# Decoder layer: PSUM placement of the transposed row maxima and its bank bookkeeping on the Tensor and Scalar engines

A Trainium2 kernel in raw Bass, reviewed for correctness before it was run.

## The reference

~~~python
import numpy as np
import jax
import jax.numpy as jnp
def _softmax(x, axis=-1):
    return jax.nn.softmax(x, axis=axis)
def _gelu(x):
    return jax.nn.gelu(x, approximate=True)
def _silu(x):
    return jax.nn.silu(x)
def _sigmoid(x):
    return jax.nn.sigmoid(x)
def _layernorm(x, axis=-1, eps=1e-05):
    m = jnp.mean(x, axis=axis, keepdims=True)
    v = jnp.var(x, axis=axis, keepdims=True)
    return (x - m) / jnp.sqrt(v + eps)
def _scatter_add(tgt, idx, src, axis=0):
    return tgt.at[idx].add(src)
def _segment_sum(src, seg, n):
    return jax.ops.segment_sum(src, seg, n)
kernel_name = 'mk_decoder_preln_d1_seqx_r8_9c7a1d'
def setup_inputs(seed: int=0):
    np.random.seed(seed)
    _w = jnp.asarray
    def _rec_inputs():
        import jax
        import jax.numpy as jnp
        _rk = jax.random.key(seed)
        x = -0.0002928 + 1 * jax.random.normal(jax.random.fold_in(_rk, 1), (4, 512, 128), jnp.float32)
        _lenS = 512 - jax.random.randint(jax.random.fold_in(_rk, 7), (4,), 0, max(1, 512 // 4) + 1, jnp.int32)
        _lenS2 = 32 - jax.random.randint(jax.random.fold_in(_rk, 8), (4,), 0, max(1, 32 // 4) + 1, jnp.int32)
        _ctx_768P = jax.random.normal(jax.random.fold_in(_rk, 11), (4, 16, 96), jnp.float32)
        _ctx_768c = jax.random.dirichlet(jax.random.fold_in(_rk, 511), 0.3 * jnp.ones((16,), jnp.float32), (4, 32))
        _ctx_768t = jnp.einsum('bsk,bkd->bsd', _ctx_768c, _ctx_768P)
        _ctx_768t = _ctx_768t * jax.lax.rsqrt(jnp.mean(jnp.square(_ctx_768t)) + 1e-12) * 0.953939
        ctx_768 = 2.09791e-05 + 1.00001 * (_ctx_768t + 0.3 * jax.random.normal(jax.random.fold_in(_rk, 611), (4, 32, 96), jnp.float32))
        return (x, ctx_768)
    x, ctx_768 = _rec_inputs()
    def _L0_attn_setup():
        import jax, jax.numpy as jnp
        import numpy as np
        D_MODEL = 128
        N_HEADS = 16
        HEAD_DIM = D_MODEL // N_HEADS
        KV_LATENT = 32
        LN_EPS = 1e-05
        def apply_rope(x):
            b, h, t, d = x.shape
            half = d // 2
            pos = jnp.arange(t, dtype=x.dtype)[:, None]
            inv_freq = 1.0 / 10000.0 ** (jnp.arange(half, dtype=x.dtype) / half)
            angles = pos * inv_freq[None, :]
            sin = jnp.sin(angles)[None, None]
            cos = jnp.cos(angles)[None, None]
            x1, x2 = (x[..., :half], x[..., half:])
            return jnp.concatenate([x1 * cos - x2 * sin, x1 * sin + x2 * cos], axis=-1)
        key = jax.random.key(seed)
        ks = jax.random.split(key, 6)
        d, L = (D_MODEL, KV_LATENT)
        s = 1.0 / np.sqrt(d)
        sl = 1.0 / np.sqrt(L)
        return {'x': jax.random.normal(ks[0], (2, 256, d), dtype=jnp.float32), 'W_q': jax.random.uniform(ks[1], (d, d), jnp.float32, -s, s), 'W_dkv': jax.random.uniform(ks[2], (d, L), jnp.float32, -s, s), 'W_uk': jax.random.uniform(ks[3], (L, d), jnp.float32, -sl, sl), 'W_uv': jax.random.uniform(ks[4], (L, d), jnp.float32, -sl, sl), 'W_o': jax.random.uniform(ks[5], (d, d), jnp.float32, -s, s), 'ln_gamma': jnp.ones((L,), jnp.float32), 'ln_beta': jnp.zeros((L,), jnp.float32)}
    _L0_attn_all = _L0_attn_setup()
    _L0_attn_in = {k: v for k, v in _L0_attn_all.items() if k in ('W_q', 'W_dkv', 'W_uk', 'W_uv', 'W_o', 'ln_gamma', 'ln_beta')}
    del _L0_attn_all
    def _L0_xattn_setup():
        import jax, jax.numpy as jnp
        import numpy as np
        H = 8
        D = 64
        SCALE = D ** (-0.5)
        key = jax.random.key(seed)
        ks = jax.random.split(key, 7)
        B, Nq, Nkv = (2, 256, 256)
        Cq, Ck, I = (128, 96, H * D)
        return {'x': jax.random.normal(ks[0], (B, Nq, Cq), jnp.float32), 'context': jax.random.normal(ks[1], (B, Nkv, Ck), jnp.float32), 'Wq': jax.random.normal(ks[2], (Cq, I), jnp.float32) * Cq ** (-0.5), 'Wk': jax.random.normal(ks[3], (Ck, I), jnp.float32) * Ck ** (-0.5), 'Wv': jax.random.normal(ks[4], (Ck, I), jnp.float32) * Ck ** (-0.5), 'Wo': jax.random.normal(ks[5], (I, Cq), jnp.float32) * I ** (-0.5), 'bo': jnp.zeros((Cq,), jnp.float32)}
    _L0_xattn_all = _L0_xattn_setup()
    _L0_xattn_in = {k: v for k, v in _L0_xattn_all.items() if k in ('Wq', 'Wk', 'Wv', 'Wo', 'bo')}
    del _L0_xattn_all
    def _L0_ffn_setup():
        import jax, jax.numpy as jnp
        import numpy as np
        BLOCK = 16
        _GRID = jnp.array([0.0, 0.5, 1.0, 1.5, 2.0, 3.0, 4.0, 6.0], dtype=jnp.float32)
        _MID = jnp.array([0.25, 0.75, 1.25, 1.75, 2.5, 3.5, 5.0], dtype=jnp.float32)
        def fp4_quant_dequant(x):
            shape = x.shape
            xb = x.reshape(shape[:-1] + (shape[-1] // BLOCK, BLOCK))
            scale = jnp.max(jnp.abs(xb), axis=-1, keepdims=True) / 6.0
            scale = jnp.maximum(scale, jnp.float32(1e-12))
            xn = xb / scale
            idx = jnp.searchsorted(_MID, jnp.abs(xn))
            q = _GRID[idx] * jnp.sign(xn) * scale
            return q.reshape(shape)
        def fp4_linear(x, w):
            xq = fp4_quant_dequant(x)
            wq = fp4_quant_dequant(w)
            return jnp.einsum('bsk,nk->bsn', xq, wq)
        key = jax.random.key(seed)
        k1, k2, k3, k4 = jax.random.split(key, 4)
        H, I = (128, 352)
        x = jax.random.normal(k1, (4, 512, H), dtype=jnp.float32)
        w_gate = jax.random.normal(k2, (I, H), dtype=jnp.float32) * 0.02
        w_up = jax.random.normal(k3, (I, H), dtype=jnp.float32) * 0.02
        w_down = jax.random.normal(k4, (H, I), dtype=jnp.float32) * 0.02
        return {'x': x, 'w_gate': w_gate, 'w_up': w_up, 'w_down': w_down}
    _L0_ffn_all = _L0_ffn_setup()
    _L0_ffn_in = {k: v for k, v in _L0_ffn_all.items() if k in ('w_gate', 'w_up', 'w_down')}
    del _L0_ffn_all
    return {'x': x, 'ctx_768': ctx_768, 'L0_attn_W_q': _L0_attn_in['W_q'], 'L0_attn_W_dkv': _L0_attn_in['W_dkv'], 'L0_attn_W_uk': _L0_attn_in['W_uk'], 'L0_attn_W_uv': _L0_attn_in['W_uv'], 'L0_attn_W_o': _L0_attn_in['W_o'], 'L0_attn_ln_gamma': _L0_attn_in['ln_gamma'], 'L0_attn_ln_beta': _L0_attn_in['ln_beta'], 'L0_xattn_Wq': _L0_xattn_in['Wq'], 'L0_xattn_Wk': _L0_xattn_in['Wk'], 'L0_xattn_Wv': _L0_xattn_in['Wv'], 'L0_xattn_Wo': _L0_xattn_in['Wo'], 'L0_xattn_bo': _L0_xattn_in['bo'], 'L0_ffn_w_gate': _L0_ffn_in['w_gate'], 'L0_ffn_w_up': _L0_ffn_in['w_up'], 'L0_ffn_w_down': _L0_ffn_in['w_down']}
def reference(x, ctx_768, L0_attn_W_q, L0_attn_W_dkv, L0_attn_W_uk, L0_attn_W_uv, L0_attn_W_o, L0_attn_ln_gamma, L0_attn_ln_beta, L0_xattn_Wq, L0_xattn_Wk, L0_xattn_Wv, L0_xattn_Wo, L0_xattn_bo, L0_ffn_w_gate, L0_ffn_w_up, L0_ffn_w_down):
    import jax
    import jax.numpy as jnp
    def _L0_attn_ref(x, W_q, W_dkv, W_uk, W_uv, W_o, ln_gamma, ln_beta):
        import jax, jax.numpy as jnp
        import numpy as np
        D_MODEL = 128
        N_HEADS = 16
        HEAD_DIM = D_MODEL // N_HEADS
        KV_LATENT = 32
        LN_EPS = 1e-05
        def apply_rope(x):
            b, h, t, d = x.shape
            half = d // 2
            pos = jnp.arange(t, dtype=x.dtype)[:, None]
            inv_freq = 1.0 / 10000.0 ** (jnp.arange(half, dtype=x.dtype) / half)
            angles = pos * inv_freq[None, :]
            sin = jnp.sin(angles)[None, None]
            cos = jnp.cos(angles)[None, None]
            x1, x2 = (x[..., :half], x[..., half:])
            return jnp.concatenate([x1 * cos - x2 * sin, x1 * sin + x2 * cos], axis=-1)
        b, t, _ = x.shape
        q = (x @ W_q).reshape(b, t, N_HEADS, HEAD_DIM).transpose(0, 2, 1, 3)
        lat = x @ W_dkv
        mu = jnp.mean(lat, axis=-1, keepdims=True)
        var = jnp.mean(jnp.square(lat - mu), axis=-1, keepdims=True)
        lat = (lat - mu) * jax.lax.rsqrt(var + LN_EPS) * ln_gamma + ln_beta
        k = (lat @ W_uk).reshape(b, t, N_HEADS, HEAD_DIM).transpose(0, 2, 1, 3)
        v = (lat @ W_uv).reshape(b, t, N_HEADS, HEAD_DIM).transpose(0, 2, 1, 3)
        q = apply_rope(q)
        k = apply_rope(k)
        scores = jnp.einsum('bhqd,bhkd->bhqk', q, k) / jnp.sqrt(jnp.float32(HEAD_DIM))
        causal = jnp.tril(jnp.ones((t, t), dtype=bool))
        scores = jnp.where(causal[None, None], scores, -jnp.inf)
        attn = jax.nn.softmax(scores, axis=-1)
        out = jnp.einsum('bhqk,bhkd->bhqd', attn, v)
        out = out.transpose(0, 2, 1, 3).reshape(b, t, D_MODEL)
        return out @ W_o
    def _L0_xattn_ref(x, context, Wq, Wk, Wv, Wo, bo):
        import jax, jax.numpy as jnp
        import numpy as np
        H = 8
        D = 64
        SCALE = D ** (-0.5)
        B, Nq, _ = x.shape
        Nkv = context.shape[1]
        q = (x @ Wq).reshape(B, Nq, H, D)
        k = (context @ Wk).reshape(B, Nkv, H, D)
        v = (context @ Wv).reshape(B, Nkv, H, D)
        sim = jnp.einsum('bihd,bjhd->bhij', q, k) * SCALE
        attn = jax.nn.softmax(sim, axis=-1)
        out = jnp.einsum('bhij,bjhd->bihd', attn, v).reshape(B, Nq, H * D)
        return out @ Wo + bo
    def _L0_ffn_ref(x, w_gate, w_up, w_down):
        import jax, jax.numpy as jnp
        import numpy as np
        BLOCK = 16
        _GRID = jnp.array([0.0, 0.5, 1.0, 1.5, 2.0, 3.0, 4.0, 6.0], dtype=jnp.float32)
        _MID = jnp.array([0.25, 0.75, 1.25, 1.75, 2.5, 3.5, 5.0], dtype=jnp.float32)
        def fp4_quant_dequant(x):
            shape = x.shape
            xb = x.reshape(shape[:-1] + (shape[-1] // BLOCK, BLOCK))
            scale = jnp.max(jnp.abs(xb), axis=-1, keepdims=True) / 6.0
            scale = jnp.maximum(scale, jnp.float32(1e-12))
            xn = xb / scale
            idx = jnp.searchsorted(_MID, jnp.abs(xn))
            q = _GRID[idx] * jnp.sign(xn) * scale
            return q.reshape(shape)
        def fp4_linear(x, w):
            xq = fp4_quant_dequant(x)
            wq = fp4_quant_dequant(w)
            return jnp.einsum('bsk,nk->bsn', xq, wq)
        gate = fp4_linear(x, w_gate)
        y = fp4_linear(x, w_up)
        h = jax.nn.silu(gate) * y
        return fp4_linear(h, w_down)
    x = x + _L0_attn_ref(_layernorm(x, axis=-1), L0_attn_W_q, L0_attn_W_dkv, L0_attn_W_uk, L0_attn_W_uv, L0_attn_W_o, L0_attn_ln_gamma, L0_attn_ln_beta)
    x = x + _L0_xattn_ref(_layernorm(x, axis=-1), ctx_768, L0_xattn_Wq, L0_xattn_Wk, L0_xattn_Wv, L0_xattn_Wo, L0_xattn_bo)
    x = x + _L0_ffn_ref(_layernorm(x, axis=-1), L0_ffn_w_gate, L0_ffn_w_up, L0_ffn_w_down)
    return x
_drawn_inputs = setup_inputs
def setup_inputs(seed=0):
    import zlib
    import numpy as np
    out = dict(_drawn_inputs(seed))
    spreads = {'L0_attn_ln_gamma': (1.0, 0.6), 'L0_attn_ln_beta': (0.0, 0.1), 'L0_xattn_bo': (0.0, 0.1)}
    factors = {'L0_attn_W_q': 2.886,
     'L0_attn_W_uk': 2.991,
     'L0_ffn_w_gate': 6.585,
     'L0_ffn_w_up': 6.374,
     'L0_ffn_w_down': 6.398}
    for name, (base, spread) in spreads.items():
        noise = np.random.default_rng([zlib.crc32(name.encode()), seed]).standard_normal(out[name].shape)
        drawn = base * np.exp(spread * noise) if base else spread * noise
        out[name] = jnp.asarray(drawn.astype(out[name].dtype))
    for name, factor in factors.items():
        out[name] = (out[name] * factor).astype(out[name].dtype)
    return out
~~~

## The kernel before

This version passed the check below.

Parts that the change does not touch are left out, as marked.

~~~python
import concourse.bass as bass
from concourse import mybir
from contextlib import ExitStack
B, S, DM = 4, 512, 128
P = 128
NT = S // P
H, HD = 16, 8
LAT = 32
NG, GH = 4, 4
XH, XD, XK, CW = 8, 64, 32, 96
XI = XH * XD
FF = 352
BLK = 16
FFB = FF // BLK
WALL = 3 * P + 3 * P + FF
R = 4
RX = R + 1
G2 = 2
EPS = 1e-5
SCALE = float(HD) ** -0.5
XSCALE = float(XD) ** -0.5
ROUND = 1.5 * 2.0 ** 22
BIT_DOWN = 1.0 - 2.0 ** -24
GRID = 2.0 ** 22
SIXTH_UP = (1.0 + 2.0 ** -23) / 6.0
NEG = -1.0e30
SPLIT = 6 * HD
Q_PARTS = [(0, 3), (0, 2), (0, 1)]
K_PARTS = [(0, 0, 0), (1, 1), (2,)]
MX_BANK, PV_BANK = 4, 7
ORDERS = [[(0, 0), (0, 1), (1, 0), (1, 1), (2, 0), (2, 1), (3, 0), (3, 1)],
          [(3, 0), (2, 0), (3, 1), (2, 1), (1, 0), (0, 0), (1, 1), (0, 1)],
          [(3, 0), (2, 0), (1, 0), (3, 1), (0, 0), (2, 1), (1, 1), (0, 1)],
          [(3, 0), (3, 1), (2, 0), (2, 1), (1, 0), (1, 1), (0, 0), (0, 1)]]
SUBS = [(b, i, half) for b in range(B) for i, half in ORDERS[b]]
NSUB = len(SUBS)
HH = H // 2
NSTACK = 3
PAIRS = [1, 2, 4, 4]
def before(counts):
    return [sum(counts[:n]) for n in range(len(counts) + 1)]
MAXES = before([2 * PAIRS[i] for _, i, _ in SUBS])
SCORES = before([i + 1 for _, i, _ in SUBS])
FIRST_OF = [min(u for u, (_, _, half) in enumerate(SUBS) if SUBS[u][0] == b and half == h) for b in range(B) for h in range(2)]
LAST_OF = [max(u for u, (_, _, half) in enumerate(SUBS) if SUBS[u][0] == b and half == h) for b in range(B) for h in range(2)]
ROWS = sorted((max(u for u, sub in enumerate(SUBS) if sub[:2] == (b, t)) + 1, t) for b in range(B) for t in range(NT))
ROW_READY, ROW_TILE = [u for u, _ in ROWS], [t for _, t in ROWS]
T = 100
LAST = (B - 1) * NT
SPACE = RX * 3 * P + R * (6 * P + 3 * XH * XK + 3 * FF + 3 * P)
HALF = 64
TWO_MINUS_ONES = -(1.0 + 0xBF80 * 2.0 ** -23)
SUB_AT = [0, 20, 40, 80, 120, 180, 240, 320, 400, 480, 540, 620, 680, 720, 740, 780, 800, 880, 940, 980, 1060, 1080, 1140, 1180, 1200, 1280, 1360, 1420, 1480, 1520, 1560, 1580]
PAIR_AT = {0: [-105], 1: [-105, -85], 2: [-105, -90, -75, -60], 3: [-105, -85, -65, -45]}
MAX_AT = {0: [-104, -103], 1: [-104, -103, -84, -83], 2: [-104, -103, -89, -88, -74, -73, -59, -58], 3: [-104, -103, -84, -83, -64, -63, -44, -43]}
PARTS_AT = {0: [-82, -80], 1: [-62, -60], 2: [-42, -40], 3: [-22, -20]}
TURN_AT = {0: [-78], 1: [-58], 2: [-38], 3: [-18]}
NROWS_AT = {0: [-77], 1: [-57], 2: [-37], 3: [-17]}
PLACE_AT = {0: [-76], 1: [-56], 2: [-36], 3: [-16]}
SCORE_AT = {0: [0], 1: [0, 20], 2: [0, 20, 40], 3: [0, 20, 40, 60]}
EXP_AT = {0: [1], 1: [1, 21], 2: [1, 21, 41], 3: [1, 21, 41, 61]}
MASK_AT = {0: [4], 1: [4], 2: [4], 3: [4]}
VALUE_AT = {0: [30, 34, 40, 41, 42, 43], 1: [50, 54, 60, 61, 62, 63], 2: [70, 74, 80, 81, 82, 83], 3: [90, 94, 100, 101, 102, 103]}
PROJECT_AT = {"stats": 0, "mv": 1, "var": 2, "rstd": 3, "shift": 5, "xn": 20, "xnT_mm": 30, "xnT": 31, "lat_mm": 40, "lat": 41,
# ... lines 65 to 75 left out
ROW_AT = {"attT_mm": 20, "attT": 21, "o_mm": 40, "x1": 41, "stats2": 42, "mv2": 43, "var2": 50, "rstd2": 51, "xn2T_mm": 90, "xn2T": 91, "sim": 110, "xmax": 111, "xsh": 112, "xexp": 120, "xden": 130,
# ... lines 77 to 81 left out
ROW_AT_END = dict(ROW_AT)
ROW_FIRST = [66, 146, 266, 426, 646, 706, 806, 831, 1086, 1166, 1206, 1231, 1386, 1506, 1586, 1626]
SET_UP_AT = [-328, -318, -308, -298, -288, -278, -268, -258, -228, -218, -208]
WEIGHT_AT = {"va0": -415, "va1": -414, "sorted": -413, "clear": -400, "max": -340, "scale": -338, "recip": -336, "norm": -334,
             "exp": -300, "clamp": -298, "sum": -296, "round": -280, "dq": -278, "bias": -218, "centred": -216, "vwosum": -217}
START, END = -T * (NG + 1), T * (4 * B + 6)
def decoder_layer(nc, x, ctx_768, L0_attn_W_q, L0_attn_W_dkv, L0_attn_W_uk, L0_attn_W_uv, L0_attn_W_o,
# ... lines 89 to 91 left out
    ALU, ACT, AX = mybir.AluOpType, mybir.ActivationFunctionType, mybir.AxisListType
    parts_dram = nc.dram_tensor("parts_dram", (2, 6, H * HD, S), bf16).ap()
    ctx = ExitStack()
    with ctx:
        def sb(name, shape, dt=f32):
            return ctx.enter_context(nc.sbuf_tensor(name, shape, dt))
        def pb(name, cols=512, dt=f32):
            return ctx.enter_context(nc.psum_tensor(name, [P, cols], dt))
# ... lines 100 to 118 left out
        def sem(name):
            return ctx.enter_context(nc.semaphore(name))
# ... lines 121 to 177 left out
        parts = sb("parts", [P, 2, 3, S], bf16)
        qs = sb("qs", [P, NSTACK * HH // 2, S], bf16)
        ks = sb("ks", [P, NSTACK * HH // 2, S], bf16)
        va = sb("va", [P, NT, H, 32])
        rmax = sb("rmax", [P, G2, 2, HH // 2])
        nparts = sb("nparts", [P, G2, 2, 2, HH // 2], bf16)
        nrows = sb("nrows", [2 * HH, G2, P], bf16)
        probs = [sb(f"probs{i}", [P, NT, HH, P]) for i in range(G2)]
        oT = sb("oT", [P, G2, 2 * P])
        rsum = sb("rsum", [P, G2, HH])
        att = sb("att", [P, G2, NT, H, HD])
        attT = late([P, R, P])
        x1 = late([P, RX, DM])
# ... lines 191 to 200 left out
        xprob = late([P, R, XH * XK])
        xprobT = late([P, RX, 2 * P])
        mv3 = sb("mv3", [P, R])
        var3 = sb("var3", [P, R])
        rstd3 = sb("rstd3", [P, R])
        x2c = late([P, R, DM])
        squares = sb("squares", [P, DM], bf16)
        scalex = sb("scalex", [P, R, DM // BLK])
        recipx = sb("recipx", [P, R, DM // BLK])
        truex = sb("truex", [P, R, DM // BLK])
        normx = late([P, R, DM])
        expx = sb("expx", [P, R, DM], bf16)
        exph = sb("exph", [P, R, FF], bf16)
        dqx = late([P, R, DM])
        dqxT = late([P, R, P])
        tanh = late([P, R, FF])
        gated = late([P, R, FF])
        hid = late([P, R, FF])
        scaleh = sb("scaleh", [P, R, FFB])
        reciph = sb("reciph", [P, R, FFB])
        dqhT = late([P, R, 3 * P])
        outr = sb("outr", [P, NT, DM])
        st2 = pb("st2", 1024)
        stp = [st2[:, 0:512], st2[:, 512:1024]]
        mxp = [pb(f"mxp{i}") for i in range(3)]
        pvp = pb("pvp")
        misc = [pb(f"misc{i}") for i in range(2)]
        banks = misc + stp + mxp + [pvp]
        def bank_of(k, side):
            return side if k < B * NT - 2 else MX_BANK + k % 2
        names = """vwosum_d centred_d truex_d bias_d shift1_d shiftl_d centre_ready va_ready consts_ready ones_ready cross_ready zeros_ready attn_w_loaded ffn_w_loaded xattn_w_loaded
            w_sorted w_max w_scale w_recip w_norm w_clamp w_exp w_sum w_round w_dq w_tr w_evac
            set_mm set_evac stats1_d mv1_d var1_d rstd1_d xn_d xnT_mm xnT_d lat_mm lat_d statsl_d mvl_d varl_d
            rstdl_d latn_d latT_mm latT_d rope_mm cos_d swapped_d turned_d roped_d high_d rest_d mid_d low_d v_mm va_d
            parts_stored0 parts_stored1 q_half0 q_half1 k_half0 k_half1
            mx_mm rmax_d nhigh_d nlow_d nrows_mm nrows_d nrows_placed0 nrows_placed1 st_mm probs_d masked_d pv_mm oT_d
            oTT_mm rsum_d att_d attT_mm attT_d o_mm x1_d stats2_d mv2_d var2_d rstd2_d xn2T_mm xn2T_d
            sim_mm xmax_d xsh_d xexp_d xden_d xrden_d xprob_d xprobT_mm xprobT_d xo_mm x2_d
            mv3_d var3_d rstd3_d maxx_d scalex_d recipx_d normx_d expx_d sumx_d roundx_d dqx_d
            dqxT_mm dqxT_d gate_mm tanh_d gated_d up_mm hid_d maxh_d scaleh_d reciph_d normh_d exph_d
            sumh_d roundh_d dqh_d dqhT_mm dqhT_d down_mm outr_d""".split()
        s = {n: sem(n) for n in names}
        x_loaded = [sem(f"x_loaded{b}") for b in range(B)]
        stored = [sem(f"stored{t}") for t in range(NT)]
        def wait(eng, name, value):
            if not isinstance(value, int):
                eng.wait_ge(s[name], value)
                eng.nop(nofuse=True)
            elif value > 0:
                eng.wait_ge(s[name], value)
        def stack_of(b, half):
            return (2 * b + half) % NSTACK * HH // 2
        def key_tile(u, n):
            return SUBS[u][1] if n == 0 else n - 1
        def blocks(ap):
# ... lines 256 to 274 left out
        def by_tick(steps):
# ... lines 276 to 278 left out
            return due
        due_slots = {name: by_tick((SUB_AT[u] + at, (u, n)) for u in range(NSUB) for n, at in enumerate(table[SUBS[u][1]]))
                     for name, table in (("pair", PAIR_AT), ("max", MAX_AT), ("parts", PARTS_AT), ("turn", TURN_AT),
                                         ("nrows", NROWS_AT), ("place", PLACE_AT), ("score", SCORE_AT),
                                         ("exp", EXP_AT), ("mask", MASK_AT), ("value", VALUE_AT))}
        due_rows = by_tick((ROW_FIRST[k] + at, (k, step)) for k in range(B * NT)
# ... lines 285 to 289 left out
        def _(sp):
# ... lines 291 to 306 left out
            def load_stacks(b, half):
                h = 2 * b + half
                if h >= NSTACK:
                    wait(sp, "st_mm", SCORES[LAST_OF[h - NSTACK] + 1])
                if b == 0:
                    wait(sp, "ones_ready", 2)
# ... lines 313 to 319 left out
            def place_max(u):
                wait(sp, "nrows_d", u + 1)
                b, i, half = SUBS[u]
                c = stack_of(b, half)
                for r in range(2):
                    sp.dma_start(qs[HALF * r + SPLIT:HALF * r + SPLIT + 2, c:c + HH // 2, i * P:(i + 1) * P],
                                 nrows[HH * r:HH * r + HH, u % G2, :]).then_inc(s["nrows_placed" + str(u % 2)], 16)
            def store(k):
                wait(sp, "outr_d", k + 1)
# ... lines 329 to 364 left out
        def _(pool):
# ... lines 366 to 380 left out
            pool.wait_ge(s["consts_ready"], 2)
            g.tensor_scalar(centre[:, :], ident[:, :], 1.0 / DM, None, ALU.subtract).then_inc(s["centre_ready"], 1)
            def variance(mv, var, name, sl, n):
                wait(pool, "mv" + name, n + 1)
                g.tensor_scalar(var[:, sl], mv[:, sl, 1], EPS, None, ALU.add).then_inc(s["var" + name], 1)
            def deviation(var, rstd, name, sl, n):
                wait(pool, "var" + name, n + 1)
                g.tensor_tensor(rstd[:, sl], var[:, sl], halfneg[:, sl], ALU.pow).then_inc(s["rstd" + name], 1)
            def mask_probs(u):
                wait(pool, "probs_d", SCORES[u] + 1)
                m = probs[u % G2][:, SUBS[u][1], :, :]
                g.affine_select(out=m, in_=m, compare_op=ALU.is_ge, fill=0.0, base=0, pattern=[[0, HH], [1, P]],
# ... lines 393 to 460 left out
            def weights(step):
                if step == "bias":
                    pool.wait_ge(s["set_evac"], 8)
                    pool.wait_ge(s["xattn_w_loaded"], 16 * 6)
                    g.tensor_scalar(bo[:, :], bo[:, :], 1.0 / XH, None, ALU.mult).then_inc(s["bias_d"], 1)
                    pool.wait_ge(s["bias_d"], 1)
                    products = vwo[:, :, :, :].rearrange("p c b n -> p (c b) n")
                    g.tensor_tensor(products, products, bo[:, :].unsqueeze(1).to_broadcast([P, 2 * B, DM]), ALU.add)\
                        .then_inc(s["bias_d"], 1)
                if step == "centred":
                    pool.wait_ge(s["bias_d"], 2)
                    products = vwo[:, :, :, :].rearrange("p c b n -> p (c b) n")
                    pool.wait_ge(s["vwosum_d"], 1)
                    g.tensor_scalar(vwosum[:, :], vwosum[:, :], 1.0 / DM, None, ALU.mult).then_inc(s["centred_d"], 1)
                    pool.wait_ge(s["centred_d"], 1)
                    g.tensor_tensor(vwoc[:, :, :, :].rearrange("p c b n -> p (c b) n"), products,
# ... lines 477 to 501 left out
        def _(act):
            def copy(dst, src, scale=1.0):
                return nc.scalar.activation(dst, src, ACT.Copy, scale=scale)
            for dst, src in ((gamma[:, :], L0_attn_ln_gamma.rearrange("(p a) -> p a", a=1)),
# ... lines 506 to 508 left out
            def high_part(b, side):
                n = 2 * b + side
                wait(act, "roped_d", n + 1)
                wait(act, "parts_stored" + str(side), 48 * b)
                copy(parts[:, side, 0, :], roped[:, side, :]).then_inc(s["high_d"], 1)
            def mid_part(b, side):
                n = 2 * b + side
                wait(act, "rest_d", n + 1)
                copy(parts[:, side, 1, :], rest[:, side, :]).then_inc(s["mid_d"], 1)
            def norm_rows(src, dst, shift, rstd, done):
                for t in range(NT):
# ... lines 520 to 522 left out
            def project(b, step):
# ... lines 524 to 531 left out
                if step == "xnT":
                    act.wait_ge(s["xnT_mm"], b + 1)
                    copy(xnT[:, :], misc[0][:, :]).then_inc(s["xnT_d"], 1)
                if step == "lat":
                    act.wait_ge(s["lat_mm"], b + 1)
                    wait(act, "latn_d", b)
                    copy(lat[:, :, :], misc[0][:, 0:NT * LAT].rearrange("p (t l) -> p t l", l=LAT))\
                        .then_inc(s["lat_d"], 1)
                if step == "latT":
                    act.wait_ge(s["latT_mm"], b + 1)
                    wait(act, "v_mm", b)
                    nc.scalar.activation(latT[0:LAT, :], misc[0][0:LAT, :], ACT.Identity, bias=beta[:, :],
                                         scale=gamma[:, :]).then_inc(s["latT_d"], 1)
                for side in range(2):
                    if step == f"swap{side}":
                        act.wait_ge(s["cos_d"], 2 * b + side + 1)
                        wait(act, "low_d", 2 * b + side - 1)
                        copy(turned[0:P // 2, side, 1, :], banks[MX_BANK][P // 2:P, :])
                        copy(turned[P // 2:P, side, 1, :], banks[MX_BANK][0:P // 2, :]).then_inc(s["swapped_d"], 1)
                    if step == f"high{side}":
                        high_part(b, side)
# ... lines 553 to 556 left out
            def values_in(b):
# ... lines 558 to 560 left out
                wait(act, "pv_mm", NT * 2 * b)
                copy(va[:, :, :, 0:HD], misc[0][:, :].rearrange("p (t h d) -> p t h d", t=NT, d=HD))\
                    .then_inc(s["va_d"], 1)
            def set_up(step):
                m = misc[0]
                act.wait_ge(s["set_mm"], step + 1)
                if step == 0:
                    copy(contextT[:, :], m[0:CW, 0:P]).then_inc(s["set_evac"], 1)
                elif step in (1, 2):
                    src = m[:, :].rearrange("p (c k) -> p c k", c=XI // P)
                    dst = (kx, vx)[step - 1]
                    copy(dst[0:XD, 0, :, :], src[0:XD])
                    copy(dst[XD:P, 1, :, :], src[XD:P]).then_inc(s["set_evac"], 1)
                elif step == 3:
                    copy(xwqT[:, :, :], m[:, :].rearrange("p (c k) -> p c k", c=XI // P)).then_inc(s["set_evac"], 1)
                elif step in (4, 5):
                    for i in range(4):
                        last = copy(wqk[:, :, 4 * (step - 4) + i, :],
                                    m[:, i * P:(i + 1) * P].rearrange("p (b k) -> p b k", k=XK), XSCALE)
                    last.then_inc(s["set_evac"], 1)
                elif step in (6, 7):
                    copy(vwo[:, step - 6, :, :], m[:, :].rearrange("p (b n) -> p b n", b=B)).then_inc(s["set_evac"], 1)
                elif step in (8, 9):
                    copy(wguT[:, step - 8, :], m[:, 0:FF]).then_inc(s["set_evac"], 1)
                else:
                    copy(wdT[:, 0:2, :], m[:, 0:2 * P].rearrange("p (c n) -> p c n", c=2))
                    copy(wdT[0:FF - 2 * P, 2, :], m[0:FF - 2 * P, 2 * P:3 * P]).then_inc(s["set_evac"], 1)
            def exp_unit(u, n):
                act.wait_ge(s["st_mm"], SCORES[u] + n + 1)
                if n == 0:
                    wait(act, "pv_mm", u - 1)
                j = key_tile(u, n)
                nc.scalar.activation(probs[u % G2][:, j, :, :].rearrange("p h q -> p (h q)"), st2[:, :], ACT.Exp, scale=SCALE)\
                    .then_inc(s["probs_d"], 1)
            def max_high(u):
                act.wait_ge(s["rmax_d"], MAXES[u + 1])
                wait(act, "nrows_mm", u - 1)
                copy(nparts[:, u % G2, :, 0, :], rmax[:, u % G2, :, :]).then_inc(s["nhigh_d"], 1)
            def max_rows(u):
                act.wait_ge(s["nrows_mm"], u + 1)
                wait(act, "nrows_placed" + str(u % 2), 32 * (u // 2))
                copy(nrows[:, u % G2, :], banks[MX_BANK + 2][0:2 * HH, 0:P // 2].bitcast(bf16)).then_inc(s["nrows_d"], 1)
            def values_out(u):
                act.wait_ge(s["pv_mm"], u + 1)
                wait(act, "oTT_mm", u - 1)
                copy(oT[:, u % G2, :], pvp[:, 0:2 * P]).then_inc(s["oT_d"], 1)
            def row(k, step):
                r = k % R
                if step == "attT":
                    act.wait_ge(s["attT_mm"], k + 1)
                    wait(act, "o_mm", k - R + 1)
                    copy(attT[:, r, :], banks[bank_of(k, 0)][:, 0:P]).then_inc(s["attT_d"], 1)
                if step == "x1":
                    act.wait_ge(s["o_mm"], k + 1)
                    wait(act, "down_mm", k - RX + 1)
                    copy(x1[:, k % RX, :], banks[bank_of(k, 0)][:, 0:DM]).then_inc(s["x1_d"], 1)
                if step == "x2":
                    act.wait_ge(s["xo_mm"], k + 1)
                    wait(act, "normx_d", k - R + 1)
                    copy(x2c[:, r, :], banks[bank_of(k, 0)][:, 0:DM]).then_inc(s["x2_d"], 1)
                if step == "square":
                    act.wait_ge(s["x2_d"], k + 1)
                    wait(act, "var3_d", k - R + 1)
                    nc.scalar.activation(squares[:, :], x2c[:, r, :], ACT.Square, accum_out=mv3[:, r:r + 1])\
                        .then_inc(s["mv3_d"], 1)
                if step == "outr":
                    act.wait_ge(s["down_mm"], k + 1)
                    if k >= NT:
                        act.wait_ge(stored[k % NT], 16 * (k // NT))
                    copy(outr[:, k % NT, :], banks[bank_of(k, 1)][:, 0:DM]).then_inc(s["outr_d"], 1)
                if step == "xn2T":
                    act.wait_ge(s["xn2T_mm"], k + 1)
                    wait(act, "xo_mm", k - R + 1)
                    copy(xn2T[:, r, :], banks[bank_of(k, 0)][:, 0:P]).then_inc(s["xn2T_d"], 1)
                if step == "xexp":
                    act.wait_ge(s["xsh_d"], k + 1)
# ... lines 637 to 640 left out
                if step == "xprobT":
                    act.wait_ge(s["xprobT_mm"], k + 1)
                    wait(act, "down_mm", k - RX + 1)
                    copy(xprobT[:, k % RX, :], banks[bank_of(k, 0)][:, 0:2 * P]).then_inc(s["xprobT_d"], 1)
                if step == "dqxT":
                    act.wait_ge(s["dqxT_mm"], k + 1)
                    wait(act, "up_mm", k - R + 1)
                    copy(dqxT[:, r, :], banks[bank_of(k, 1)][:, 0:P]).then_inc(s["dqxT_d"], 1)
                if step == "expx":
                    act.wait_ge(s["normx_d"], k + 1)
# ... lines 651 to 656 left out
                if step == "tanh":
                    act.wait_ge(s["gate_mm"], k + 1)
                    wait(act, "dqh_d", k - R + 1)
                    nc.scalar.activation(tanh[:, r, :], banks[bank_of(k, 1)][:, 0:FF], ACT.Tanh, scale=0.5)\
                        .then_inc(s["tanh_d"], 1)
                if step == "dqhT":
                    act.wait_ge(s["dqhT_mm"], k + 1)
                    wait(act, "down_mm", k - R + 1)
                    copy(dqhT[:, r, 0:2 * P], banks[bank_of(k, 1)][:, 0:2 * P])
                    copy(dqhT[0:FF - 2 * P, r, 2 * P:3 * P], banks[bank_of(k, 1)][0:FF - 2 * P, 2 * P:3 * P])\
                        .then_inc(s["dqhT_d"], 1)
            act.wait_ge(s["consts_ready"], 1)
            nc.scalar.activation(warm[:, :], halfneg[:, :], ACT.Exp)
            copy(ks[HALF + 32:P, :, :].rearrange("p c n -> p (c n)"),
                 halfneg[HALF + 32:P, 0:1].to_broadcast([32, NSTACK * HH // 2 * S]), 2.0).then_inc(s["ones_ready"], 1)
            act.wait_ge(s["attn_w_loaded"], 16 * 9)
            act.wait_ge(s["consts_ready"], 2)
# ... lines 674 to 693 left out
        def _(dve):
            v = nc.vector
            def row_stats(src, stats, name, tiles, n, places=None):
                for t, at in zip(tiles, places or tiles):
                    last = v.bn_stats(stats[:, t, :], src[:, at, :])
                last.then_inc(s["stats" + name], 1)
            def row_moments(stats, mv, name, tiles, n):
# ... lines 701 to 703 left out
                last.then_inc(s["mv" + name], 1)
            def norm_rows(src, dst, mv, rstd, name, tiles, n, done, places=None):
                wait(dve, "rstd" + name, n + 1)
                for t, at in zip(tiles, places or tiles):
# ... lines 708 to 839 left out
            def row(k, step):
                r = k % R
                sim = banks[bank_of(k, 0)][:, 0:XH * XK].rearrange("p (h k) -> p h k", k=XK)
                if step == "stats2":
                    dve.wait_ge(s["x1_d"], k + 1)
# ... lines 845 to 874 left out
                if step == "gated":
                    dve.wait_ge(s["tanh_d"], k + 1)
                    v.scalar_tensor_tensor(gated[:, r, :], tanh[:, r, :], 1.0, banks[bank_of(k, 1)][:, 0:FF], ALU.add,
                                           ALU.mult).then_inc(s["gated_d"], 1)
                if step == "hid":
                    dve.wait_ge(s["up_mm"], k + 1)
                    wait(dve, "dqhT_mm", k - R + 1)
                    v.scalar_tensor_tensor(hid[:, r, :], gated[:, r, :], 0.5, banks[bank_of(k, 1)][:, 0:FF], ALU.mult,
                                           ALU.mult).then_inc(s["hid_d"], 1)
                if step == "maxh":
                    dve.wait_ge(s["hid_d"], k + 1)
                    wait(dve, "dqh_d", k - R + 1)
                    block_max(hid[:, r, :], scaleh[:, r, :], "maxh_d")
                if step == "scaleh":
                    block_scale(scaleh[:, r, :], "maxh_d", "scaleh_d", k)
                if step == "reciph":
                    block_recip(scaleh[:, r, :], reciph[:, r, :], "scaleh_d", "reciph_d", k)
                if step == "sumh":
                    to_grid(tanh[:, r, :], exph[:, r, :], "exph_d", "sumh_d", k)
                if step == "roundh":
                    to_grid(tanh[:, r, :], exph[:, r, :], "sumh_d", "roundh_d", k)
            v.memset(ks[32:HALF, :, :].rearrange("p c n -> p (c n)").bitcast(f32), TWO_MINUS_ONES)                .then_inc(s["ones_ready"], 1)
            for tick in range(START, END):
                for n, i in due_slots["value"].get(tick, ()):
                    if i == 4:
                        sum_recip(n)
                    if i == 5:
                        normalise(n)
                for k, step in due_rows.get(tick, ()):
                    row(k, step)
                for b, step in due_batches.get(tick, ()):
                    project(b, step)
                for step in due_weights.get(tick, ()):
                    weights(step)
                for n, m in due_slots["max"].get(tick, ()):
                    max_unit(n, m)
        @block.tensor
        def _(pe):
            mm, tr = nc.tensor.matmul, nc.tensor.transpose
            reader = [None, None] + 2 * [("probs_d", SCORES[NSUB])] + 4 * [None]
            def claim(bank, name, count):
                if reader[bank]:
                    wait(pe, *reader[bank])
                reader[bank] = (name, count)
                return banks[bank]
            def project(b, step):
                if step == "xnT_mm":
                    pe.wait_ge(s["xn_d"], b + 1)
                    m = claim(0, "xnT_d", b + 1)
                    for t in range(NT):
                        last = tr(m[:, t * P:(t + 1) * P], xn[:, t, :], ident[:, :])
                    last.then_inc(s["xnT_mm"], 1)
                if step == "lat_mm":
                    pe.wait_ge(s["xnT_d"], b + 1)
                    if b == 0:
                        pe.wait_ge(s["attn_w_loaded"], 16 * 9)
                    m = claim(0, "lat_d", b + 1)
                    for t in range(NT):
                        last = mm(m[:, t * LAT:(t + 1) * LAT], xnT[:, t * P:(t + 1) * P], wdkv[:, :],
                                  start=True, stop=True)
                    last.then_inc(s["lat_mm"], 1)
                if step == "latT_mm":
                    pe.wait_ge(s["latn_d"], b + 1)
                    m = claim(0, "latT_d", b + 1)
                    for t in range(NT):
                        last = tr(m[0:LAT, t * P:(t + 1) * P], latn[:, t, :], ident[:, :])
                    last.then_inc(s["latT_mm"], 1)
                for side in range(2):
                    if step == f"rope{side}":
                        if b + side == 0:
                            pe.wait_ge(s["w_sorted"], 1)
                        m = claim(MX_BANK, "swapped_d", 2 * b + side + 1)
                        if side == 1:
                            pe.wait_ge(s["latT_d"], b + 1)
# ... lines 949 to 952 left out
            def values_in(b):
                pe.wait_ge(s["latT_d"], b + 1)
                m = claim(0, "va_d", b + 1)
                for t in range(NT):
                    last = mm(m[:, t * P:(t + 1) * P], latT[:, t * P:(t + 1) * P], wuv[:, :], start=True, stop=True)
                last.then_inc(s["v_mm"], 1)
            def set_up(step):
# ... lines 960 to 965 left out
                wait(pe, "set_evac", step)
                m = claim(0, "set_evac", step + 1)
                if step == 0:
                    last = tr(m[0:CW, 0:P], context[:, :], ident[:, :])
# ... lines 970 to 988 left out
                elif step in (8, 9):
                    for c in range(3):
                        w = min(P, FF - c * P)
                        at = (3 * (step - 8) + c) * P
                        last = tr(m[:, c * P:c * P + w], wraw[0:w, at:at + P], ident[0:w, 0:w])
                else:
                    for c in range(3):
                        w = min(P, FF - c * P)
                        last = tr(m[0:w, c * P:(c + 1) * P], wraw[:, 6 * P + c * P:6 * P + c * P + w], ident[:, :])
                last.then_inc(s["set_mm"], 1)
            def max_pair(u, p):
                b, i, half = SUBS[u]
                if p == 0 and u == FIRST_OF[2 * b + half]:
                    pe.wait_ge(s["k_half" + str(half)], 32 * (b + 1))
                    pe.wait_ge(s["q_half" + str(half)], 32 * (b + 1))
                w, k = P * (i + 1), HH // 2 // PAIRS[i]
                units = [claim(MX_BANK + n % 3, "rmax_d", n + 1) for n in (MAXES[u] + 2 * p, MAXES[u] + 2 * p + 1)]
                for e in range(k):
                    c = stack_of(b, half) + p * k + e
                    for r in range(2):
                        rows = slice(HALF * r, HALF * r + SPLIT)
                        last = mm(units[r][:, e * w:(e + 1) * w], qs[rows, c, i * P:(i + 1) * P], ks[rows, c, 0:w],
                                  start=True, stop=True)
                        if e == k - 1:
                            last.then_inc(s["mx_mm"], 1)
            def max_rows(u):
                pe.wait_ge(s["nlow_d"], u + 1)
                m = claim(MX_BANK + 2, "nrows_d", u + 1)[0:2 * HH, 0:P // 2].bitcast(bf16)
                tr(m[:, :], nparts[:, u % G2, :, :, :].rearrange("p r a h -> p (r a h)"), identb[:, :])\
                    .then_inc(s["nrows_mm"], 1)
            def score_unit(u, n):
                if n == 0:
                    pe.wait_ge(s["nrows_placed" + str(u % 2)], 32 * (u // 2 + 1))
                wait(pe, "probs_d", SCORES[u] + n)
                b, i, half = SUBS[u]
                j = key_tile(u, n)
                for h in range(HH // 2):
                    c = stack_of(b, half) + h
                    for r in range(2):
                        rows = slice(HALF * r, HALF * r + SPLIT + 2)
                        last = mm(stp[r][:, h * P:(h + 1) * P], ks[rows, c, j * P:(j + 1) * P],
                                  qs[rows, c, i * P:(i + 1) * P], start=True, stop=True)
                last.then_inc(s["st_mm"], 1)
            def values(u, r):
                b, i, half = SUBS[u]
                if r == 0:
                    pe.wait_ge(s["masked_d"], u + 1)
                    pe.wait_ge(s["probs_d"], SCORES[u + 1])
                    pe.wait_ge(s["va_d"], b + 1)
                    claim(PV_BANK, "oT_d", u + 1)
                for j in range(i + 1):
                    for h in range(HH // 2):
                        last = mm(pvp[32 * h:32 * h + 32, r * P:(r + 1) * P], va[:, j, HH * half + 2 * h + r, :],
                                  probs[u % G2][:, j, HH // 2 * r + h, :], start=(j == 0), stop=(j == i),
                                  tile_position=(0, 32 * h))
                if r == 1:
                    last.then_inc(s["pv_mm"], 1)
            def values_turned(u):
                pe.wait_ge(s["oT_d"], u + 1)
                m = claim(PV_BANK, "att_d", u + 1)
                for r in range(2):
                    last = tr(m[:, r * P:(r + 1) * P], oT[:, u % G2, r * P:(r + 1) * P], ident[:, :])
                last.then_inc(s["oTT_mm"], 1)
            def row(k, step):
                r, b, t = k % R, k // NT, ROW_TILE[k]
                if step == "attT_mm":
                    pe.wait_ge(s["att_d"], ROW_READY[k])
                    m = claim(bank_of(k, 0), "attT_d", k + 1)
                    tr(m[:, 0:P], att[:, b % G2, t, :, :].rearrange("p h d -> p (h d)"), ident[:, :])\
                        .then_inc(s["attT_mm"], 1)
                if step == "o_mm":
                    pe.wait_ge(s["attT_d"], k + 1)
                    m = claim(bank_of(k, 0), "x1_d", k + 1)
                    mm(m[:, 0:DM], ident[:, :], xin[:, b, t, :], start=True, stop=False)
                    mm(m[:, 0:DM], attT[:, r, :], wo[:, :], start=False, stop=True).then_inc(s["o_mm"], 1)
                if step == "xn2T_mm":
                    pe.wait_ge(s["x1_d"], k + 1)
                    m = claim(bank_of(k, 0), "xn2T_d", k + 1)
                    tr(m[:, 0:P], x1[:, k % RX, :], ident[:, :]).then_inc(s["xn2T_mm"], 1)
                if step == "sim":
                    pe.wait_ge(s["xn2T_d"], k + 1)
                    m = claim(bank_of(k, 0), "xsh_d", k + 1)
                    mm(m[:, 0:XH * XK], xn2T[:, r, :], wqk[:, b, :, :].rearrange("p h k -> p (h k)"),
                       start=True, stop=True).then_inc(s["sim_mm"], 1)
                if step == "xprobT_mm":
                    pe.wait_ge(s["xprob_d"], k + 1)
                    m = claim(bank_of(k, 0), "xprobT_d", k + 1)
                    for c in range(2):
                        last = tr(m[:, c * P:(c + 1) * P], xprob[:, r, c * P:(c + 1) * P], ident[:, :])
                    last.then_inc(s["xprobT_mm"], 1)
                if step == "xo":
                    pe.wait_ge(s["xprobT_d"], k + 1)
                    if k == 0:
                        pe.wait_ge(s["centred_d"], 2)
                    m = claim(bank_of(k, 0), "x2_d", k + 1)
                    mm(m[:, 0:DM], xn2T[:, r, :], centre[:, :], start=True, stop=False)
                    for c in range(2):
# ... lines 1086 to 1088 left out
                if step == "dqxT_mm":
                    pe.wait_ge(s["dqx_d"], k + 1)
                    m = claim(bank_of(k, 1), "dqxT_d", k + 1)
                    tr(m[:, 0:P], dqx[:, r, :], ident[:, :]).then_inc(s["dqxT_mm"], 1)
                if step == "gate":
# ... lines 1094 to 1136 left out
_INS = ['x', 'ctx_768', 'L0_attn_W_q', 'L0_attn_W_dkv', 'L0_attn_W_uk', 'L0_attn_W_uv', 'L0_attn_W_o',
# ... lines 1138 to 1147 left out
def kernel(**inputs):
# ... lines 1149 to 1155 left out
    for name, a in [(n, inputs[n]) for n in _INS] + [("rope_cos", cos), ("rope_sin", sin)]:
        a = _np.ascontiguousarray(a)
        arrays[f"in_{name}"] = a
        args[name] = nc.dram_tensor(f"in_{name}", a.shape, _mybir.dt.from_np(a.dtype), kind="ExternalInput").ap()
    args["out0"] = nc.dram_tensor("out_0", (B, S, DM), _mybir.dt.float32, kind="ExternalOutput").ap()
# ... lines 1161 to 1164 left out
~~~

## The change

The transposed row maxima of the self-attention (`nrows`) previously shared the third score-maximum bank, so a maximum pair that needed that bank had to wait for the Scalar copy of `nrows`. The change puts the small `[16, 128]` bf16 transpose into the unused upper half of `pvp`, whose first 256 columns hold the attention values. A new index `NR_BANK` with its own `reader` entry tracks that region, so the three `mxp` banks serve the maxima and the other users of `MX_BANK` without this extra dependency.

~~~diff
--- before.py
+++ after.py
@@ -26,9 +26,9 @@
 NEG = -1.0e30
 SPLIT = 6 * HD
 Q_PARTS = [(0, 3), (0, 2), (0, 1)]
 K_PARTS = [(0, 0, 0), (1, 1), (2,)]
-MX_BANK, PV_BANK = 4, 7
+MX_BANK, PV_BANK, NR_BANK = 4, 7, 8
 ORDERS = [[(0, 0), (0, 1), (1, 0), (1, 1), (2, 0), (2, 1), (3, 0), (3, 1)],
           [(3, 0), (2, 0), (3, 1), (2, 1), (1, 0), (0, 0), (1, 1), (0, 1)],
           [(3, 0), (2, 0), (1, 0), (3, 1), (0, 0), (2, 1), (1, 1), (0, 1)],
           [(3, 0), (3, 1), (2, 0), (2, 1), (1, 0), (1, 1), (0, 0), (0, 1)]]
@@ -224,9 +224,9 @@
         stp = [st2[:, 0:512], st2[:, 512:1024]]
         mxp = [pb(f"mxp{i}") for i in range(3)]
         pvp = pb("pvp")
         misc = [pb(f"misc{i}") for i in range(2)]
-        banks = misc + stp + mxp + [pvp]
+        banks = misc + stp + mxp + [pvp, pvp[:, 2 * P:4 * P]]
         def bank_of(k, side):
             return side if k < B * NT - 2 else MX_BANK + k % 2
         names = """vwosum_d centred_d truex_d bias_d shift1_d shiftl_d centre_ready va_ready consts_ready ones_ready cross_ready zeros_ready attn_w_loaded ffn_w_loaded xattn_w_loaded
             w_sorted w_max w_scale w_recip w_norm w_clamp w_exp w_sum w_round w_dq w_tr w_evac
@@ -598,9 +598,9 @@
                 copy(nparts[:, u % G2, :, 0, :], rmax[:, u % G2, :, :]).then_inc(s["nhigh_d"], 1)
             def max_rows(u):
                 act.wait_ge(s["nrows_mm"], u + 1)
                 wait(act, "nrows_placed" + str(u % 2), 32 * (u // 2))
-                copy(nrows[:, u % G2, :], banks[MX_BANK + 2][0:2 * HH, 0:P // 2].bitcast(bf16)).then_inc(s["nrows_d"], 1)
+                copy(nrows[:, u % G2, :], banks[NR_BANK][0:2 * HH, 0:P // 2].bitcast(bf16)).then_inc(s["nrows_d"], 1)
             def values_out(u):
                 act.wait_ge(s["pv_mm"], u + 1)
                 wait(act, "oTT_mm", u - 1)
                 copy(oT[:, u % G2, :], pvp[:, 0:2 * P]).then_inc(s["oT_d"], 1)
@@ -910,9 +910,9 @@
                     max_unit(n, m)
         @block.tensor
         def _(pe):
             mm, tr = nc.tensor.matmul, nc.tensor.transpose
-            reader = [None, None] + 2 * [("probs_d", SCORES[NSUB])] + 4 * [None]
+            reader = [None, None] + 2 * [("probs_d", SCORES[NSUB])] + 5 * [None]
             def claim(bank, name, count):
                 if reader[bank]:
                     wait(pe, *reader[bank])
                 reader[bank] = (name, count)
@@ -1012,9 +1012,9 @@
                         if e == k - 1:
                             last.then_inc(s["mx_mm"], 1)
             def max_rows(u):
                 pe.wait_ge(s["nlow_d"], u + 1)
-                m = claim(MX_BANK + 2, "nrows_d", u + 1)[0:2 * HH, 0:P // 2].bitcast(bf16)
+                m = claim(NR_BANK, "nrows_d", u + 1)[0:2 * HH, 0:P // 2].bitcast(bf16)
                 tr(m[:, :], nparts[:, u % G2, :, :, :].rearrange("p r a h -> p (r a h)"), identb[:, :])\
                     .then_inc(s["nrows_mm"], 1)
             def score_unit(u, n):
                 if n == 0:
~~~

## The check

The check is the build for the chip, then a run in the instruction-level simulator with its race detector on. The run must end, and the outputs must be finite and agree with the reference within bounds. The ways it can end:

A. it passes
B. a data race: two accesses to the same memory (SBUF, PSUM or DRAM) that nothing orders, a PSUM bank conflict among them
C. a semaphore race: a wait that different increments can meet, or an increment or clear that is not ordered with a wait and can change what the wait sees
D. deadlock or hang: instructions wait on each other for ever, whether the build finds the cycle, the simulator stops, or the run times out
E. NaN or inf turns up in an output or on the way
F. wrong values: finite, but they differ from the reference by more than the check allows
G. a read of memory that was never written or still holds another tile's data, or an access out of bounds
H. the build refuses the kernel: no space, an operand or instruction that the hardware rules do not allow, or a check of the builder such as low-precision accumulation
I. the chip stops the program with an error

## The review, before the run

**Layout and build.** `pvp` has 512 fp32 columns, one 2 KiB bank. `values` and `values_turned` use columns 0 to 255. The new entry `pvp[:, 2 * P:4 * P]`, sliced `[0:2 * HH, 0:P // 2]` and bitcast, covers partitions 0-15 and fp32 columns 256-319. That is `[16, 128]` in bf16, even in length and 4-byte aligned. Slicing a stored AP is already done with `stp`. `reader` grows to nine entries, matching nine banks. Nothing here looks refusable.

**The region itself.** The Tensor engine writes in `max_rows`, and the Scalar engine reads after `nrows_mm >= u + 1`. The next transpose waits through `claim(NR_BANK, "nrows_d", u + 1)`. Those bytes are safe from trip to trip.

**Lost ordering on bank 6.** Maximum pairs there no longer wait for `nrows_d`. `nparts` is still protected by `nrows_mm`, `nrows` by `nrows_placed`, and the transpose by `nlow_d`. No wait was added and no count changed, so no new deadlock or semaphore confusion is visible.

**Accumulation bits.** A start, or a 2-byte transpose, clears written-bits over the bank, not data. Each `values(u, r)` call issues all its j steps without another Tensor instruction between them, and r=1 uses new columns. The new transpose falls between calls, so no open sum is broken. Values stay as before.

**The physical bank.** This deserves the least trust. `NR_BANK` and `PV_BANK` are two entries in `reader` for one bank. `claim(PV_BANK, ...)` never waits for `nrows_d`, and `claim(NR_BANK, ...)` never waits for `oT_d` or `att_d`. The Trainium skill's PSUM page says that two engines touching one bank and 32-partition quadrant collide even at disjoint columns. It asks for ordering by bank, not by address. Both users touch quadrant 0.

Ticks for sub 3 (i=1, `SUB_AT` 80) and sub 5 (i=2, `SUB_AT` 180):
- 140: `nlow_d` for sub 5, from `PARTS_AT` -40.
- 141: the Tensor engine runs `values_turned(3)` into columns 0-255.
- 142: the Tensor engine runs `max_rows(5)` into columns 256-319, from `TURN_AT` -38.
- 142 and 143: the Vector engine runs `sum_recip(3)` and `normalise(3)`. `claim(PV_BANK, "att_d", u + 1)` names them as the readers of the bank.
- 143: the Scalar engine copies `nrows` for sub 5.

At 142 the Tensor engine waits for `nlow_d >= 6` and for the previous `nrows_d`. Neither follows `att_d` of sub 3. The nearest `attT_mm` steps, at 86 and 166, do not fall between. So a Tensor write and a Vector read of one bank are unordered. The pattern returns at 642, 702, 962, 1082, 1102, 1382 and 1502.

A second pair has the Scalar engine reading. `max_rows(3)` is at tick 22, its Scalar copy is at 23 behind `exp_unit(1, 0)` at 21, and `values(0, 0)` is at 30. That step waits for `masked_d >= 1`, `probs_d >= 1` and `va_d >= 1`, and its first `claim` finds no reader. `probs_d >= 1` comes from the exponential at tick 1, before the copy. A batch step in the omitted lines might order this pair by accident, but cannot order the one at 142.

Before the change each bank had one `reader` entry, so every handover in the lines shown was ordered by bank. The remaining doubt is whether the detector compares banks or only bytes. By bytes, the columns are disjoint and the run would pass.

**Numerics and fresh memory.** The same transpose and copy run, and every byte read was written first.

Chances: A 0.25, B 0.66, C 0.01, D 0.02, E 0.01, F 0.02, G 0.01, H 0.01, I 0.01.

Forecast: B

## The result

The version failed with a data race.

~~~text
PsumBankConflict: PSUM bank conflict (core 0): PE WRITE(pvp) and the earlier Activation READ(pvp) both use PSUM bank 5, partitions 0-31, and nothing orders them: the earlier instruction is Activation instruction #53 and engine PE is only synchronized with Activation instructions through #51. Two engines may not access one 2048-byte PSUM bank within the same 32-partition quadrant at the same time, reads included and whether or not their bytes overlap (here partitions 0-15 on Activation and 0-31 on PE): the bank is one single-ported RAM per partition and the hardware does not arbitrate. On trn2 the NEFF runs to completion and NRT reports TRAINIUM_NC_ERROR_TYPE_PSUM_COLLISION (NRT_EXEC_COMPLETED_WITH_ERR, code 1004), a colliding read can return corrupted data and a colliding Activation or DVE write is mostly dropped; measured for every pairing of a PE write, an Activation read or write and a DVE read or write in one block, clean across quadrants and across banks. Order the two with a semaphore wait, or put them on different banks. (neuron-cc's scheduler fences such pairs, in a pass concourse does not run; Tile serializes the accesses to each PSUM bank.)
Prior Instruction I-1035 : ACT Activation wait:S[nrows_placed1]>=32 out=[dt.bfloat16@nrows_set+128:[[256, 16], [1, 128]]] in=[dt.bfloat16@pvp_set+512:[[1024, 16], [1, 128]], 0, 1, 0] func=ActivationFunctionType.Copy  update:S[nrows_d]++1
Current Instruction I-3999 :  PE Matmult wait:S[va_d]>=1 out=[dt.float32@pvp_set:[[512, 32], [1, 128]]] in=[dt.float32@probs0_set:[[4096, 128], [1, 128]], dt.float32@va_set:[[2048, 128], [1, 32]]] start_tensor_calc=True stop_tensor_calc=True tile_size=(128, 32) tile_position=(0, 0) 
~~~

## The repair

A later version passed the same check. Against the failing version:

~~~diff
--- before.py
+++ after.py
@@ -21,19 +21,20 @@
 XSCALE = float(XD) ** -0.5
 ROUND = 1.5 * 2.0 ** 22
 BIT_DOWN = 1.0 - 2.0 ** -24
 GRID = 2.0 ** 22
 SIXTH_UP = (1.0 + 2.0 ** -23) / 6.0
 NEG = -1.0e30
 SPLIT = 6 * HD
 Q_PARTS = [(0, 3), (0, 2), (0, 1)]
 K_PARTS = [(0, 0, 0), (1, 1), (2,)]
-MX_BANK, PV_BANK, NR_BANK = 4, 7, 8
+MX_BANK, PV_BANK = 4, 7
+NROWS_BANK = [6] * (4 * B * 2)
 ORDERS = [[(0, 0), (0, 1), (1, 0), (1, 1), (2, 0), (2, 1), (3, 0), (3, 1)],
           [(3, 0), (2, 0), (3, 1), (2, 1), (1, 0), (0, 0), (1, 1), (0, 1)],
           [(3, 0), (2, 0), (1, 0), (3, 1), (0, 0), (2, 1), (1, 1), (0, 1)],
           [(3, 0), (3, 1), (2, 0), (2, 1), (1, 0), (1, 1), (0, 0), (0, 1)]]
 SUBS = [(b, i, half) for b in range(B) for i, half in ORDERS[b]]
 NSUB = len(SUBS)
 HH = H // 2
 NSTACK = 3
 PAIRS = [1, 2, 4, 4]
@@ -219,19 +220,19 @@
         scaleh = sb("scaleh", [P, R, FFB])
         reciph = sb("reciph", [P, R, FFB])
         dqhT = late([P, R, 3 * P])
         outr = sb("outr", [P, NT, DM])
         st2 = pb("st2", 1024)
         stp = [st2[:, 0:512], st2[:, 512:1024]]
         mxp = [pb(f"mxp{i}") for i in range(3)]
         pvp = pb("pvp")
         misc = [pb(f"misc{i}") for i in range(2)]
-        banks = misc + stp + mxp + [pvp, pvp[:, 2 * P:4 * P]]
+        banks = misc + stp + mxp + [pvp]
         def bank_of(k, side):
             return side if k < B * NT - 2 else MX_BANK + k % 2
         names = """vwosum_d centred_d truex_d bias_d shift1_d shiftl_d centre_ready va_ready consts_ready ones_ready cross_ready zeros_ready attn_w_loaded ffn_w_loaded xattn_w_loaded
             w_sorted w_max w_scale w_recip w_norm w_clamp w_exp w_sum w_round w_dq w_tr w_evac
             set_mm set_evac stats1_d mv1_d var1_d rstd1_d xn_d xnT_mm xnT_d lat_mm lat_d statsl_d mvl_d varl_d
             rstdl_d latn_d latT_mm latT_d rope_mm cos_d swapped_d turned_d roped_d high_d rest_d mid_d low_d v_mm va_d
             parts_stored0 parts_stored1 q_half0 q_half1 k_half0 k_half1
             mx_mm rmax_d nhigh_d nlow_d nrows_mm nrows_d nrows_placed0 nrows_placed1 st_mm probs_d masked_d pv_mm oT_d
             oTT_mm rsum_d att_d attT_mm attT_d o_mm x1_d stats2_d mv2_d var2_d rstd2_d xn2T_mm xn2T_d
@@ -593,19 +594,19 @@
                 nc.scalar.activation(probs[u % G2][:, j, :, :].rearrange("p h q -> p (h q)"), st2[:, :], ACT.Exp, scale=SCALE)\
                     .then_inc(s["probs_d"], 1)
             def max_high(u):
                 act.wait_ge(s["rmax_d"], MAXES[u + 1])
                 wait(act, "nrows_mm", u - 1)
                 copy(nparts[:, u % G2, :, 0, :], rmax[:, u % G2, :, :]).then_inc(s["nhigh_d"], 1)
             def max_rows(u):
                 act.wait_ge(s["nrows_mm"], u + 1)
                 wait(act, "nrows_placed" + str(u % 2), 32 * (u // 2))
-                copy(nrows[:, u % G2, :], banks[NR_BANK][0:2 * HH, 0:P // 2].bitcast(bf16)).then_inc(s["nrows_d"], 1)
+                copy(nrows[:, u % G2, :], banks[NROWS_BANK[u]][0:2 * HH, 0:P // 2].bitcast(bf16)).then_inc(s["nrows_d"], 1)
             def values_out(u):
                 act.wait_ge(s["pv_mm"], u + 1)
                 wait(act, "oTT_mm", u - 1)
                 copy(oT[:, u % G2, :], pvp[:, 0:2 * P]).then_inc(s["oT_d"], 1)
             def row(k, step):
                 r = k % R
                 if step == "attT":
                     act.wait_ge(s["attT_mm"], k + 1)
                     wait(act, "o_mm", k - R + 1)
@@ -905,19 +906,19 @@
                 for b, step in due_batches.get(tick, ()):
                     project(b, step)
                 for step in due_weights.get(tick, ()):
                     weights(step)
                 for n, m in due_slots["max"].get(tick, ()):
                     max_unit(n, m)
         @block.tensor
         def _(pe):
             mm, tr = nc.tensor.matmul, nc.tensor.transpose
-            reader = [None, None] + 2 * [("probs_d", SCORES[NSUB])] + 5 * [None]
+            reader = [None, None] + 2 * [("probs_d", SCORES[NSUB])] + 4 * [None]
             def claim(bank, name, count):
                 if reader[bank]:
                     wait(pe, *reader[bank])
                 reader[bank] = (name, count)
                 return banks[bank]
             def project(b, step):
                 if step == "xnT_mm":
                     pe.wait_ge(s["xn_d"], b + 1)
                     m = claim(0, "xnT_d", b + 1)
@@ -1007,19 +1008,19 @@
                     c = stack_of(b, half) + p * k + e
                     for r in range(2):
                         rows = slice(HALF * r, HALF * r + SPLIT)
                         last = mm(units[r][:, e * w:(e + 1) * w], qs[rows, c, i * P:(i + 1) * P], ks[rows, c, 0:w],
                                   start=True, stop=True)
                         if e == k - 1:
                             last.then_inc(s["mx_mm"], 1)
             def max_rows(u):
                 pe.wait_ge(s["nlow_d"], u + 1)
-                m = claim(NR_BANK, "nrows_d", u + 1)[0:2 * HH, 0:P // 2].bitcast(bf16)
+                m = claim(NROWS_BANK[u], "nrows_d", u + 1)[0:2 * HH, 0:P // 2].bitcast(bf16)
                 tr(m[:, :], nparts[:, u % G2, :, :, :].rearrange("p r a h -> p (r a h)"), identb[:, :])\
                     .then_inc(s["nrows_mm"], 1)
             def score_unit(u, n):
                 if n == 0:
                     pe.wait_ge(s["nrows_placed" + str(u % 2)], 32 * (u // 2 + 1))
                 wait(pe, "probs_d", SCORES[u] + n)
                 b, i, half = SUBS[u]
                 j = key_tile(u, n)
                 for h in range(HH // 2):
~~~

## Which parts matter

Each of these was run through the same check:

- only the part of the repair at lines 228 to 228 (from `banks = misc + stp + mxp + [pvp, pvp[:, 2 * P:4 * P]]`) of the failing version: was refused by the build ("IndexError: list index out of range /   line 1161, in kernel: decoder_layer(nc, **args) /   line 501, in decoder_layer: @block.scalar")
- only the part of the repair at lines 914 to 914 (from `reader = [None, None] + 2 * [("probs_d", SCORES[NSUB])] + 5 * [None]`) of the failing version: was refused by the build ("IndexError: list index out of range /   line 911, in decoder_layer: @block.tensor /   line 1123, in _: max_rows(n)")
- the repair without its part at lines 228 to 228 (from `banks = misc + stp + mxp + [pvp, pvp[:, 2 * P:4 * P]]`) of the failing version: passed the check
- the repair without its part at lines 914 to 914 (from `reader = [None, None] + 2 * [("probs_d", SCORES[NSUB])] + 5 * [None]`) of the failing version: passed the check

## Why

**The fault.** The change adds `pvp[:, 2 * P:4 * P]` to `banks` as index 8 and gives it its own slot in `reader`. `pvp` has 512 fp32 columns, so indices 7 and 8 are one physical PSUM bank with two separate ordering records. `claim(PV_BANK, ...)` consults only `reader[7]` and `claim(NR_BANK, ...)` only `reader[8]`. The columns are disjoint, but the simulator's rule is per bank and 32-partition quadrant.

**Which instructions met.** The prior instruction waits `nrows_placed1>=32` and reads `pvp_set+512`, which is 512 bf16 elements, or fp32 column 256. In the Scalar `max_rows`, `"nrows_placed" + str(u % 2)` with `32 * (u // 2)` equal to 32 and u odd gives u = 3. The current instruction waits `va_d>=1`, so b = 0. It reads `probs0`, starts `va` at offset 0, and has start and stop both true, so i = 0. It is the first matmul of `values(0, 0)`.

**The order of events.** Sub 3 has i = 1 and `SUB_AT` 80.
- Tick 22: the Tensor engine transposes into columns 256-319 (`TURN_AT` -58).
- Tick 23: the Scalar engine copies them out (`NROWS_AT` -57), behind `exp_unit(1, 0)` at 21.
- Tick 30: the Tensor engine issues `values(0, 0)` into columns 0-127 of the same bank.

`values(0, 0)` waits `masked_d >= 1`, `probs_d >= SCORES[1]`, which is 1, and `va_d >= 1`. It then calls `claim(PV_BANK, "oT_d", u + 1)`. That is the first claim of index 7, so `reader[7]` is `None` and nothing is awaited. The needed wait, `nrows_d >= 4`, sits in `reader[8]`. It is used only at the next `claim(NR_BANK, ...)`, for sub 4 at tick 82. `nrows_placed1` for sub 3 would imply the copy as well, but `score_unit(3, 0)` waits for it only at tick 80. Hence the Tensor engine is synchronized with Scalar instructions through #51, while the copy is #53. The text shown does not say which instruction #51 is.

**The repair.** `NROWS_BANK` holds 6 for every sub. The Scalar copy reads `banks[NROWS_BANK[u]]`, and the Tensor transpose does `claim(NROWS_BANK[u], ...)`. Index 6 is `MX_BANK + 2`, the earlier placement. That bank has a single reader entry, so the next maximum pair there waits for `nrows_d` and the transpose waits for the previous reader. `pvp` is left to the attention values alone. This is a cure, not a silenced check, and it gives the dependency back.

**Lines that do not matter.** The repair without line 228 passed, and so did the repair without line 914: an unused `banks[8]` or a spare `reader` slot is harmless. Applied alone, each was refused with an IndexError, because index 8 was still in use. The three linked edits (constant, copy, claim) were not run separately or without the other two. The first and the uses depend on each other by name.

**Not settled.** The output shown reports one conflict. Whether the Vector reads of `pvp`, such as the pair at tick 142, would also be reported was not run. Keeping the new placement with one shared reader record was not run either.

## On a chip

The fault can do harm on a chip. The Trainium skill's PSUM page reports that a TensorE write and a ScalarE read overlapping in one bank and quadrant raise `PSUM_COLLISION` (status 1004) and can return wrong read data, even at disjoint columns. Here that could corrupt `nrows`, but nothing shown says how often the two would overlap in time in this kernel.

## The review in hindsight

The review was right. The deciding step was "`NR_BANK` and `PV_BANK` are two entries in `reader` for one bank", joined to the rule that ordering goes by bank and not by address.

It also named the very pair the tool reported: the copy for `max_rows(3)` at tick 23 against `values(0, 0)` at tick 30. It noted that this step's "first `claim` finds no reader" and that `probs_d >= 1` comes from before the copy.

Its emphasis lay on another pair. It put the Vector pair at tick 142 first and hedged the earlier pair with "A batch step in the omitted lines might order this pair by accident". The tool shows that nothing did. That doubt rested on lines left out, so it was fair. The pair at 142 is neither confirmed nor refuted, since the message reports the earlier pair alone.

Its other doubt, whether the detector compares banks or bytes, is answered by the message: "reads included and whether or not their bytes overlap".

## What to carry to other kernels

When a change moves a buffer into free columns of a PSUM bank already in use, list every engine that touches that bank in the same quadrant, and check order by bank, since disjoint columns give no protection. Where a kernel tracks the last reader per bank index, two indices over one physical bank split that record, and each claim misses the other's reader. Check the first claim of an index in particular, since it may have no reader to wait for.
